# A change to a kernel

A Trainium2 kernel in Tile. Each change is traced through the code before it is run; then its result is given, and at the end why.

## The reference

~~~python
import numpy as np
import jax
import jax.numpy as jnp
def _softmax(x, axis=-1):
    return jax.nn.softmax(x, axis=axis)
def _gelu(x):
    return jax.nn.gelu(x, approximate=True)
def _silu(x):
    return jax.nn.silu(x)
def _sigmoid(x):
    return jax.nn.sigmoid(x)
def _layernorm(x, axis=-1, eps=1e-5):
    m = jnp.mean(x, axis=axis, keepdims=True)
    v = jnp.var(x, axis=axis, keepdims=True)
    return (x - m) / jnp.sqrt(v + eps)
def _scatter_add(tgt, idx, src, axis=0):
    return tgt.at[idx].add(src)
def _segment_sum(src, seg, n):
    return jax.ops.segment_sum(src, seg, n)
kernel_name = 'mk_conv_preact_d2_conv_nchw48_bc757a'
def setup_inputs(seed: int = 0):
    np.random.seed(seed)
    _w = jnp.asarray
    def _rec_inputs():
        import jax
        import jax.numpy as jnp
        _gk = jax.random.key(seed)
        x = -0.0004039 + 1 * jax.random.normal(jax.random.fold_in(_gk, 1), (32, 48, 64, 128), jnp.float32)
        return x
    x = _rec_inputs()
    def _L0_conv_setup():
        import jax, jax.numpy as jnp
        import numpy as np
        B, C, H, W = (32, 48, 64, 128)
        K = 5
        def _conv1d(x, w, b):
            y = jax.lax.conv_general_dilated(x, w, window_strides=(1,), padding=[(2, 2)], dimension_numbers=('NCH', 'OIH', 'NCH'))
            return y + b[None, :, None]
        key = jax.random.key(seed)
        ks = jax.random.split(key, 7)
        s = 0.02
        return {'x': jax.random.normal(ks[0], (B, C, H, W), dtype=jnp.float32), 'down_w': jax.random.normal(ks[1], (C, C, K), dtype=jnp.float32) * s, 'down_b': jax.random.normal(ks[2], (C,), dtype=jnp.float32) * s, 'right_w': jax.random.normal(ks[3], (C, C, K), dtype=jnp.float32) * s, 'right_b': jax.random.normal(ks[4], (C,), dtype=jnp.float32) * s, 'left_w': jax.random.normal(ks[5], (C, C, K), dtype=jnp.float32) * s, 'left_b': jax.random.normal(ks[6], (C,), dtype=jnp.float32) * s}
    _L0_conv_all = _L0_conv_setup()
    _L0_conv_in = {k: v for k, v in _L0_conv_all.items() if k in ('down_w', 'down_b', 'right_w', 'right_b', 'left_w', 'left_b', )}
    del _L0_conv_all
    def _L1_conv_setup():
        import jax, jax.numpy as jnp
        import numpy as np
        B, C, H, W = (32, 48, 64, 128)
        K = 5
        def _conv1d(x, w, b):
            y = jax.lax.conv_general_dilated(x, w, window_strides=(1,), padding=[(2, 2)], dimension_numbers=('NCH', 'OIH', 'NCH'))
            return y + b[None, :, None]
        key = jax.random.key(seed)
        ks = jax.random.split(key, 7)
        s = 0.02
        return {'x': jax.random.normal(ks[0], (B, C, H, W), dtype=jnp.float32), 'down_w': jax.random.normal(ks[1], (C, C, K), dtype=jnp.float32) * s, 'down_b': jax.random.normal(ks[2], (C,), dtype=jnp.float32) * s, 'right_w': jax.random.normal(ks[3], (C, C, K), dtype=jnp.float32) * s, 'right_b': jax.random.normal(ks[4], (C,), dtype=jnp.float32) * s, 'left_w': jax.random.normal(ks[5], (C, C, K), dtype=jnp.float32) * s, 'left_b': jax.random.normal(ks[6], (C,), dtype=jnp.float32) * s}
    _L1_conv_all = _L1_conv_setup()
    _L1_conv_in = {k: v for k, v in _L1_conv_all.items() if k in ('down_w', 'down_b', 'right_w', 'right_b', 'left_w', 'left_b', )}
    del _L1_conv_all
    return {
        "x": x,
        "L0_conv_down_w": _L0_conv_in["down_w"],
        "L0_conv_down_b": _L0_conv_in["down_b"],
        "L0_conv_right_w": _L0_conv_in["right_w"],
        "L0_conv_right_b": _L0_conv_in["right_b"],
        "L0_conv_left_w": _L0_conv_in["left_w"],
        "L0_conv_left_b": _L0_conv_in["left_b"],
        "L1_conv_down_w": _L1_conv_in["down_w"],
        "L1_conv_down_b": _L1_conv_in["down_b"],
        "L1_conv_right_w": _L1_conv_in["right_w"],
        "L1_conv_right_b": _L1_conv_in["right_b"],
        "L1_conv_left_w": _L1_conv_in["left_w"],
        "L1_conv_left_b": _L1_conv_in["left_b"],
    }
def reference(x, L0_conv_down_w, L0_conv_down_b, L0_conv_right_w, L0_conv_right_b, L0_conv_left_w, L0_conv_left_b, L1_conv_down_w, L1_conv_down_b, L1_conv_right_w, L1_conv_right_b, L1_conv_left_w, L1_conv_left_b):
    import jax
    import jax.numpy as jnp
    def _L0_conv_ref(x, down_w, down_b, right_w, right_b, left_w, left_b):
        import jax, jax.numpy as jnp
        import numpy as np
        B, C, H, W = (32, 48, 64, 128)
        K = 5
        def _conv1d(x, w, b):
            y = jax.lax.conv_general_dilated(x, w, window_strides=(1,), padding=[(2, 2)], dimension_numbers=('NCH', 'OIH', 'NCH'))
            return y + b[None, :, None]
        Bb, Cc, Hh, Ww = x.shape
        def step(w, b):
            def f(carry, inp):
                nxt = inp + _conv1d(carry, w, b)
                return (nxt, nxt)
            return f
        xs = jnp.moveaxis(x, 2, 0)
        d0 = xs[0]
        _, d_rest = jax.lax.scan(step(down_w, down_b), d0, xs[1:])
        D = jnp.concatenate([d0[None], d_rest], 0)
        seq = jnp.concatenate([D[Hh - 3::-1], D[Hh - 1:Hh]], 0)
        u0 = D[Hh - 1]
        _, u_rest = jax.lax.scan(step(down_w, down_b), u0, seq)
        U = jnp.concatenate([u0[None], u_rest], 0)[::-1]
        ws = jnp.moveaxis(jnp.moveaxis(U, 0, 2), 3, 0)
        r0 = ws[0]
        _, r_rest = jax.lax.scan(step(right_w, right_b), r0, ws[1:])
        R = jnp.concatenate([r0[None], r_rest], 0)
        l0 = R[Ww - 1]
        _, l_rest = jax.lax.scan(step(left_w, left_b), l0, R[Ww - 2::-1])
        L = jnp.concatenate([l0[None], l_rest], 0)[::-1]
        return jnp.moveaxis(L, 0, 3)
    def _L1_conv_ref(x, down_w, down_b, right_w, right_b, left_w, left_b):
        import jax, jax.numpy as jnp
        import numpy as np
        B, C, H, W = (32, 48, 64, 128)
        K = 5
        def _conv1d(x, w, b):
            y = jax.lax.conv_general_dilated(x, w, window_strides=(1,), padding=[(2, 2)], dimension_numbers=('NCH', 'OIH', 'NCH'))
            return y + b[None, :, None]
        Bb, Cc, Hh, Ww = x.shape
        def step(w, b):
            def f(carry, inp):
                nxt = inp + _conv1d(carry, w, b)
                return (nxt, nxt)
            return f
        xs = jnp.moveaxis(x, 2, 0)
        d0 = xs[0]
        _, d_rest = jax.lax.scan(step(down_w, down_b), d0, xs[1:])
        D = jnp.concatenate([d0[None], d_rest], 0)
        seq = jnp.concatenate([D[Hh - 3::-1], D[Hh - 1:Hh]], 0)
        u0 = D[Hh - 1]
        _, u_rest = jax.lax.scan(step(down_w, down_b), u0, seq)
        U = jnp.concatenate([u0[None], u_rest], 0)[::-1]
        ws = jnp.moveaxis(jnp.moveaxis(U, 0, 2), 3, 0)
        r0 = ws[0]
        _, r_rest = jax.lax.scan(step(right_w, right_b), r0, ws[1:])
        R = jnp.concatenate([r0[None], r_rest], 0)
        l0 = R[Ww - 1]
        _, l_rest = jax.lax.scan(step(left_w, left_b), l0, R[Ww - 2::-1])
        L = jnp.concatenate([l0[None], l_rest], 0)[::-1]
        return jnp.moveaxis(L, 0, 3)
    def _gn(v, G=16, eps=1e-5):
        B_, C_, H_, W_ = v.shape
        g = v.reshape(B_, G, C_ // G, H_, W_)
        m = jnp.mean(g, axis=(2, 3, 4), keepdims=True)
        s = jnp.var(g, axis=(2, 3, 4), keepdims=True)
        return ((g - m) / jnp.sqrt(s + eps)).reshape(v.shape)
    def _ln_c(v, eps=1e-6):
        m = jnp.mean(v, axis=1, keepdims=True)
        s = jnp.var(v, axis=1, keepdims=True)
        return (v - m) / jnp.sqrt(s + eps)
    def _ln_t(v, eps=1e-5):
        m = jnp.mean(v, axis=-1, keepdims=True)
        s = jnp.var(v, axis=-1, keepdims=True)
        return (v - m) / jnp.sqrt(s + eps)
    def _to_tokens(v):
        B_, C_, H_, W_ = v.shape
        return v.reshape(B_, C_, H_ * W_).transpose(0, 2, 1)
    def _from_tokens(t, like):
        B_, C_, H_, W_ = like.shape
        return t.transpose(0, 2, 1).reshape(B_, C_, H_, W_)
    x = x + _L0_conv_ref(_gn(x), L0_conv_down_w, L0_conv_down_b, L0_conv_right_w, L0_conv_right_b, L0_conv_left_w, L0_conv_left_b)
    x = x + _L1_conv_ref(_gn(x), L1_conv_down_w, L1_conv_down_b, L1_conv_right_w, L1_conv_right_b, L1_conv_left_w, L1_conv_left_b)
    return x
~~~

## The kernel

This version passes the check below.

~~~python
from contextlib import ExitStack
import concourse.bass as bass
import concourse.tile as tile
from concourse import mybir
from concourse._compat import with_exitstack
F32 = mybir.dt.float32
AF = mybir.ActivationFunctionType
ALU = mybir.AluOpType
C = 48
ODD = 64
P = ODD + C
TAPS = 5
GROUPS = 16
GN_EPS = 1e-5
G = 4
LANES = 2
NX = 3
DOWN, RIGHT, LEFT = range(3)
SIDES = (slice(0, C), slice(ODD, ODD + C))
@with_exitstack
def kernel_body(
    ctx: ExitStack,
    tc: tile.TileContext,
    x: bass.AP,
    w: bass.AP,
    bias: bass.AP,
    mask: bass.AP,
    out: bass.AP,
):
    nc = tc.nc
    B, _, H, W = x.shape
    HP, WP = H // 2, W // 2
    NCHAINS = B // G
    SEG = 512
    NSEG = HP * W // SEG
    cpool = ctx.enter_context(tc.tile_pool(name="cpool", bufs=1))
    carry_pool = ctx.enter_context(tc.tile_pool(name="carry", bufs=3))
    stat_pool = ctx.enter_context(tc.tile_pool(name="stat", bufs=3))
    dram = ctx.enter_context(tc.tile_pool(name="dram", bufs=1, space=bass.MemoryType.DRAM))
    ps_scan = ctx.enter_context(
        tc.tile_pool(name="ps_scan", bufs=3, space=bass.MemoryType.PSUM)
    )
    ps_stat = ctx.enter_context(
        tc.tile_pool(name="ps_stat", bufs=1, space=bass.MemoryType.PSUM)
    )
    w_sb = cpool.tile([P, 2, 3, 3, P], F32, tag="w_sb", name="w_sb")
    b_sb = cpool.tile([P, 2, 3], F32, tag="b_sb", name="b_sb")
    mask_sb = cpool.tile([P, P], F32, tag="mask_sb", name="mask_sb")
    xts = [cpool.tile([P, HP, W], F32, tag=f"x{i}", name=f"x{i}") for i in range(NX)]
    maps = [
        cpool.tile([P, G, WP, 2, HP], F32, tag=f"map{i}", name=f"map{i}")
        for i in range(LANES)
    ]
    lasts = [
        cpool.tile([P, G, WP], F32, tag=f"last{i}", name=f"last{i}") for i in range(LANES)
    ]
    mid = dram.tile([B, C, H, W], F32, tag="mid", name="mid")
    for i, t in enumerate(xts + maps):
        eng = nc.vector if i % 2 else nc.gpsimd
        eng.memset(t[32:64], 0.0)
    nc.scalar.dma_start(mask_sb, mask)
    nc.scalar.dma_start(b_sb, bias)
    nc.scalar.dma_start(w_sb, w)
    free_x = {"next": 0}
    def rows(ap: bass.AP, b: int, side: int) -> bass.AP:
        return ap[b].rearrange("c (q r) w -> r c q w", r=2)[side]
    def load_x(src: bass.AP, b: int) -> bass.AP:
        xt = xts[free_x["next"]]
        free_x["next"] = (free_x["next"] + 1) % NX
        for side in range(2):
            nc.sync.dma_start(xt[SIDES[side]], rows(src, b, side))
        return xt
    def store_x(dst: bass.AP, b: int, xt: bass.AP):
        for side in range(2):
            nc.sync.dma_start(rows(dst, b, side), xt[SIDES[side]])
    def add_scan(lane: int, j: int, xt: bass.AP):
        nc.gpsimd.tensor_tensor(
            xt, xt, maps[lane][:, j].rearrange("c p r q -> c q (p r)"), ALU.add
        )
    def stats(xt: bass.AP, key: str):
        def small(n, name):
            return stat_pool.tile([P, n], F32, tag=name, name=f"{name}_{key}")
        st = stat_pool.tile([P, NSEG, 6], F32, tag="st", name=f"st_{key}")
        flat = xt.rearrange("c q w -> c (q w)")
        for s in range(NSEG):
            nc.vector.bn_stats(st[:, s, :], flat[:, bass.ts(s, SEG)])
        mv = small(2, "mv")
        nc.vector.bn_aggr(mv, st.rearrange("c s k -> c (s k)"))
        ps = ps_stat.tile([P, 2], F32, tag="ps_stat", name=f"ps_stat_{key}")
        nc.tensor.matmul(ps[:, 0:1], mask_sb, mv[:, 0:1], start=True, stop=True)
        mean = small(1, "mean")
        nc.vector.tensor_copy(mean, ps[:, 0:1])
        dev = small(1, "dev")
        nc.vector.tensor_sub(dev, mv[:, 0:1], mean)
        sq = small(1, "sq")
        nc.vector.scalar_tensor_tensor(sq, dev, dev, mv[:, 1:2], ALU.mult, ALU.add)
        nc.tensor.matmul(ps[:, 1:2], mask_sb, sq, start=True, stop=True)
        var = small(1, "var")
        nc.vector.tensor_scalar(var, ps[:, 1:2], GN_EPS, None, ALU.add)
        std = small(1, "std")
        nc.scalar.activation(std, var, AF.Sqrt)
        r0 = small(1, "r0")
        nc.vector.reciprocal(r0, std)
        t0 = small(1, "t0")
        nc.vector.scalar_tensor_tensor(t0, var, r0, r0, ALU.mult, ALU.mult)
        t1 = small(1, "t1")
        nc.vector.tensor_scalar(t1, t0, -0.5, 1.5, ALU.mult, ALU.add)
        scale = small(1, "scale")
        nc.vector.tensor_mul(scale, r0, t1)
        offset = small(1, "offset")
        nc.vector.scalar_tensor_tensor(offset, mean, -1.0, scale, ALU.mult, ALU.mult)
        return scale, offset
    def normalize(lane: int, j: int, xt: bass.AP, scale: bass.AP, offset: bass.AP):
        view = xt.rearrange("c q (p r) -> c p r q", r=2)
        for hs in range(2):
            hsl = SIDES[hs]
            nc.scalar.activation(
                maps[lane][SIDES[0], j, :, hs, :],
                view[hsl, :, 0, :],
                AF.Identity,
                bias=offset[hsl],
                scale=scale[hsl],
            )
            nc.gpsimd.tensor_scalar(
                maps[lane][SIDES[1], j, :, hs, :],
                view[hsl, :, 1, :],
                scale[hsl],
                offset[hsl],
                ALU.mult,
                ALU.add,
            )
    def step(lane: int, layer: int, way: int, key: str, prev, inp, dst):
        n = prev.shape[2]
        ps = ps_scan.tile([P, G, n], F32, tag=f"ps{lane}", name=f"ps_{key}")
        wt = w_sb[:, layer, way]
        nc.tensor.matmul(ps, wt[:, 1], prev, start=True, stop=False)
        nc.tensor.matmul(
            ps[:, :, 1:n], wt[:, 0], prev[:, :, 0 : n - 1], start=False, stop=False
        )
        nc.tensor.matmul(
            ps[:, :, 0 : n - 1], wt[:, 2], prev[:, :, 1:n], start=False, stop=True
        )
        nc.vector.scalar_tensor_tensor(
            dst, ps, b_sb[:, layer, way : way + 1], inp, ALU.add, ALU.add
        )
    def place(lane: int, h: int, carry: bass.AP):
        q, hs = divmod(h, 2)
        for ws in range(2):
            nc.scalar.copy(maps[lane][SIDES[hs], :, :, ws, q], carry[SIDES[ws]])
    def scan(lane: int, layer: int, key: str, early):
        m, last = maps[lane], lasts[lane]
        def row(h):
            return m[:, :, :, h % 2, h // 2]
        def col(v):
            return m[:, :, v // 2, v % 2, :]
        for h in range(1, H):
            dst = row(h) if h < H - 1 else last
            step(lane, layer, DOWN, f"{key}d{h}", row(h - 1), row(h), dst)
            yield
        place(lane, H - 1, last)
        prev = last
        for h in range(H - 2, -1, -1):
            carry = carry_pool.tile(
                [P, G, WP], F32, tag=f"carry{lane}", name=f"carry_{key}u{h}"
            )
            inp = row(h - 1) if h else last
            step(lane, layer, DOWN, f"{key}u{h}", prev, inp, carry)
            place(lane, h, carry)
            prev = carry
            yield
        for v in range(1, W):
            step(lane, layer, RIGHT, f"{key}r{v}", col(v - 1), col(v), col(v))
            yield
        for v in range(W - 2, -1, -1):
            if v == 24:
                early()
            step(lane, layer, LEFT, f"{key}l{v}", col(v + 1), col(v), col(v))
            yield
    def run_lane(lane: int):
        m = maps[lane]
        chains = list(range(lane, NCHAINS, LANES))
        for ci, chain in enumerate(chains):
            b0 = chain * G
            if ci == 0:
                for j in range(G):
                    xt = load_x(x, b0 + j)
                    normalize(lane, j, xt, *stats(xt, f"{chain}a{j}"))
                    yield
            for layer in range(2):
                src = x if layer == 0 else mid
                loaded = []
                def early():
                    loaded.extend(load_x(src, b0 + j) for j in range(NX - 1))
                yield from scan(lane, layer, f"{chain}L{layer}", early)
                for j in range(G):
                    xt = loaded[j]
                    add_scan(lane, j, xt)
                    if layer == 0:
                        store_x(mid, b0 + j, xt)
                        yield
                        if len(loaded) < G:
                            loaded.append(load_x(src, b0 + len(loaded)))
                        yield
                        normalize(lane, j, xt, *stats(xt, f"{chain}b{j}"))
                        yield
                    else:
                        store_x(out, b0 + j, xt)
                        yield
                        if ci + 1 < len(chains):
                            nxt = load_x(x, chains[ci + 1] * G + j)
                            yield
                        if len(loaded) < G:
                            loaded.append(load_x(src, b0 + len(loaded)))
                        yield
                        if ci + 1 < len(chains):
                            normalize(
                                lane, j, nxt, *stats(nxt, f"{chains[ci + 1]}a{j}")
                            )
                            yield
    lanes = [run_lane(i) for i in range(LANES)]
    stagger = (2 * H + 2 * W) // LANES
    live = [True] * LANES
    tick = 0
    while any(live):
        for i in range(LANES):
            if live[i] and tick >= i * stagger:
                live[i] = next(lanes[i], "end") != "end"
        tick += 1
_WAYS = ("down", "right", "left")
def _weights(np, inputs):
    w = np.zeros((P, 2, 3, 3, P), np.float32)
    b = np.zeros((P, 2, 3), np.float32)
    for layer in range(2):
        for way, name in enumerate(_WAYS):
            taps = np.asarray(inputs[f"L{layer}_conv_{name}_w"]).transpose(2, 1, 0)
            bias = np.asarray(inputs[f"L{layer}_conv_{name}_b"])
            for so in range(2):
                b[SIDES[so], layer, way] = bias
                for si in range(2):
                    for d in range(3):
                        k = 2 * (d - 1) + si - so + TAPS // 2
                        if 0 <= k < TAPS:
                            w[SIDES[si], layer, way, d, SIDES[so]] = taps[k]
    return w, b
def _group_mask(np):
    group = np.full(P, -1)
    for s in SIDES:
        group[s] = np.arange(C) // (C // GROUPS)
    same = (group[:, None] == group[None, :]) & (group[:, None] >= 0)
    return np.where(same, np.float32(GROUPS / (2 * C)), np.float32(0))
def kernel(**inputs):
    import numpy as np
    import concourse.bacc as bacc
    from concourse.bass_utils import run_bass_kernel_spmd
    x = np.ascontiguousarray(inputs["x"])
    w, b = _weights(np, inputs)
    arrays = {"in_x": x, "in_w": w, "in_b": b, "in_mask": _group_mask(np)}
    nc = bacc.Bacc("TRN2", target_bir_lowering=False, num_devices=1)
    args = [
        nc.dram_tensor(name, a.shape, mybir.dt.from_np(a.dtype), kind="ExternalInput").ap()
        for name, a in arrays.items()
    ]
    args.append(nc.dram_tensor("out_0", x.shape, F32, kind="ExternalOutput").ap())
    with tile.TileContext(nc) as tc:
        kernel_body(tc, *args)
    r = run_bass_kernel_spmd(nc, [arrays], core_ids=[0])
    return r.results[0]["out_0"]
~~~

## The check

Each version is built for the chip and then run in the instruction-level simulator with its race detector on. The run must end, and the outputs must be finite and agree with the reference within bounds. A version can fail by a data race, a semaphore race, a deadlock, NaN or inf, wrong values, a read of memory that it has not written, or a refusal by the build. The simulator fills memory that was never written with NaN and refuses most reads of bytes that still belong to an earlier tile. Tile gives a tile its slot at its first write; tiles of one tag take their slots in the order in which the code first writes them, while other ready work may be reordered; a deadlock over slots is found when the kernel is built.

## Change 1, to the kernel above

~~~diff
--- before.py
+++ after.py
@@ -14,7 +14,7 @@
 GN_EPS = 1e-5
 G = 4
 LANES = 2
-NX = 3
+NX = 2
 DOWN, RIGHT, LEFT = range(3)
 SIDES = (slice(0, C), slice(ODD, ODD + C))
 @with_exitstack
@@ -34,8 +34,8 @@
     SEG = 512
     NSEG = HP * W // SEG
     cpool = ctx.enter_context(tc.tile_pool(name="cpool", bufs=1))
-    carry_pool = ctx.enter_context(tc.tile_pool(name="carry", bufs=3))
-    stat_pool = ctx.enter_context(tc.tile_pool(name="stat", bufs=3))
+    carry_pool = ctx.enter_context(tc.tile_pool(name="carry", bufs=2))
+    stat_pool = ctx.enter_context(tc.tile_pool(name="stat", bufs=2))
     dram = ctx.enter_context(tc.tile_pool(name="dram", bufs=1, space=bass.MemoryType.DRAM))
     ps_scan = ctx.enter_context(
         tc.tile_pool(name="ps_scan", bufs=3, space=bass.MemoryType.PSUM)
@@ -46,7 +46,10 @@
     w_sb = cpool.tile([P, 2, 3, 3, P], F32, tag="w_sb", name="w_sb")
     b_sb = cpool.tile([P, 2, 3], F32, tag="b_sb", name="b_sb")
     mask_sb = cpool.tile([P, P], F32, tag="mask_sb", name="mask_sb")
-    xts = [cpool.tile([P, HP, W], F32, tag=f"x{i}", name=f"x{i}") for i in range(NX)]
+    xts = [
+        [cpool.tile([P, HP, W], F32, tag=f"x{i}_{k}", name=f"x{i}_{k}") for k in range(NX)]
+        for i in range(LANES)
+    ]
     maps = [
         cpool.tile([P, G, WP, 2, HP], F32, tag=f"map{i}", name=f"map{i}")
         for i in range(LANES)
@@ -55,18 +58,16 @@
         cpool.tile([P, G, WP], F32, tag=f"last{i}", name=f"last{i}") for i in range(LANES)
     ]
     mid = dram.tile([B, C, H, W], F32, tag="mid", name="mid")
-    for i, t in enumerate(xts + maps):
+    for i, t in enumerate(maps + [xt for lane in xts for xt in lane]):
         eng = nc.vector if i % 2 else nc.gpsimd
         eng.memset(t[32:64], 0.0)
     nc.scalar.dma_start(mask_sb, mask)
     nc.scalar.dma_start(b_sb, bias)
     nc.scalar.dma_start(w_sb, w)
-    free_x = {"next": 0}
     def rows(ap: bass.AP, b: int, side: int) -> bass.AP:
         return ap[b].rearrange("c (q r) w -> r c q w", r=2)[side]
-    def load_x(src: bass.AP, b: int) -> bass.AP:
-        xt = xts[free_x["next"]]
-        free_x["next"] = (free_x["next"] + 1) % NX
+    def load_x(lane: int, src: bass.AP, b: int) -> bass.AP:
+        xt = xts[lane][b % G % NX]
         for side in range(2):
             nc.sync.dma_start(xt[SIDES[side]], rows(src, b, side))
         return xt
@@ -177,55 +178,39 @@
             step(lane, layer, LEFT, f"{key}l{v}", col(v + 1), col(v), col(v))
             yield
     def run_lane(lane: int):
-        m = maps[lane]
         chains = list(range(lane, NCHAINS, LANES))
+        for j in range(G):
+            b = chains[0] * G + j
+            xt = load_x(lane, x, b)
+            normalize(lane, j, xt, *stats(xt, f"x{b}"))
+            yield
         for ci, chain in enumerate(chains):
             b0 = chain * G
-            if ci == 0:
-                for j in range(G):
-                    xt = load_x(x, b0 + j)
-                    normalize(lane, j, xt, *stats(xt, f"{chain}a{j}"))
-                    yield
-            for layer in range(2):
-                src = x if layer == 0 else mid
-                loaded = []
+            for layer, (src, dst) in enumerate(((x, mid), (mid, out))):
+                tiles = []
+                def fetch():
+                    tiles.append(load_x(lane, src, b0 + len(tiles)))
                 def early():
-                    loaded.extend(load_x(src, b0 + j) for j in range(NX - 1))
+                    for _ in range(NX):
+                        fetch()
                 yield from scan(lane, layer, f"{chain}L{layer}", early)
                 for j in range(G):
-                    xt = loaded[j]
+                    xt, b = tiles[j], b0 + j
                     add_scan(lane, j, xt)
+                    store_x(dst, b, xt)
+                    yield
                     if layer == 0:
-                        store_x(mid, b0 + j, xt)
-                        yield
-                        if len(loaded) < G:
-                            loaded.append(load_x(src, b0 + len(loaded)))
-                        yield
-                        normalize(lane, j, xt, *stats(xt, f"{chain}b{j}"))
-                        yield
-                    else:
-                        store_x(out, b0 + j, xt)
-                        yield
-                        if ci + 1 < len(chains):
-                            nxt = load_x(x, chains[ci + 1] * G + j)
-                            yield
-                        if len(loaded) < G:
-                            loaded.append(load_x(src, b0 + len(loaded)))
-                        yield
-                        if ci + 1 < len(chains):
-                            normalize(
-                                lane, j, nxt, *stats(nxt, f"{chains[ci + 1]}a{j}")
-                            )
-                            yield
+                        normalize(lane, j, xt, *stats(xt, f"m{b}"))
+                    elif ci + 1 < len(chains):
+                        nb = chains[ci + 1] * G + j
+                        xt = load_x(lane, x, nb)
+                        normalize(lane, j, xt, *stats(xt, f"x{nb}"))
+                    if len(tiles) < G:
+                        fetch()
+                    yield
     lanes = [run_lane(i) for i in range(LANES)]
-    stagger = (2 * H + 2 * W) // LANES
-    live = [True] * LANES
-    tick = 0
-    while any(live):
-        for i in range(LANES):
-            if live[i] and tick >= i * stagger:
-                live[i] = next(lanes[i], "end") != "end"
-        tick += 1
+    while lanes:
+        lanes = [lane for lane in lanes if next(lane, "end") != "end"]
 _WAYS = ("down", "right", "left")
 def _weights(np, inputs):
     w = np.zeros((P, 2, 3, 3, P), np.float32)
~~~

### Trace

1. Hunks in order:
   - `NX = 2`: x tiles per lane.
   - `carry` and `stat` pools go from `bufs=3` to `bufs=2`; the PSUM pools are unchanged.
   - `xts` becomes a list of two lists, tags `x{i}_{k}`, four tiles of [112, 32, 128] F32.
   - The memset loop runs over `maps` first, then the flattened x tiles.
   - `load_x(lane, src, b)` picks `xts[lane][b % G % NX]`; the rotating index `free_x` goes.
   - `run_lane`: the prologue moves out of the chain loop, `loaded` becomes `tiles`, and `fetch` is called after normalize.
   - The driver loses its stagger; both lanes start together.

2. SBUF space per partition, in bytes, since one more x tile is large.
   - x: 4 × 32·128·4 = 65536. Maps: 2 × 4·64·2·32·4 = 131072. Sum 196608.
   - `w_sb`: 2·3·3·112·4 = 8064, giving 204672. `b_sb` 24 padded to 32, `mask_sb` 448: 205152.
   - `lasts`: 2 × 1024, giving 207200.
   - carry: 2 tags × 2 × 1024 = 4096, giving 211296.
   - stat: `NSEG` = 32·128/512 = 8, so `st` is 8·6·4 = 192. Eleven small tags (mv, mean, dev, sq, var, std, r0, t0, t1, scale, offset) at 32 each are 352. Two buffers: 1088, giving 212384.
   - The Trainium skill's SBUF page gives 224 KiB active less 16 KiB of descriptor scratch, so about 208 KiB, some 212,800 bytes. About 400 bytes remain. With the old `bufs=3` the sum would be 212384 + 2048 + 544 = 214976, too much; the two pool cuts are what make it fit. A few 32-byte constants of the builder would still fit, although their size is not in the printed lines. This closes with a thin margin.

3. Does `bufs=2` starve the carry chain? At u62, `prev` is `last` and carry A is written. At u61, `step` reads A and writes carry B. At u60, `step` reads B and writes a third carry, needing A's slot. A's accessors are the matmuls of u61 and `place(lane, 62, carry)`, both earlier in code and neither dependent on u60. At the last trip, u0, the slot of u2 is freed by u1's matmuls and `place(lane, 2, carry)`. Two slots suffice. Each lane has its own tag `carry{lane}`, so the other lane holds none of them.

4. Does `bufs=2` starve the statistics? `normalize(lane, j, xt, *stats(...))` runs without a yield between the two calls, so one key's tiles are all traced before the next key's. First writes per tag follow code order, so the earliest unfinished key always holds or can obtain its slots, and its own work needs nothing from later keys. `scale` and `offset` live until the ScalarE and GpSimd reads in `normalize`; a third key waits for these. `ps_stat` with `bufs=1` is freed by `nc.vector.tensor_scalar(var, ps[:, 1:2], ...)`. Its two starts use disjoint columns, each a single matmul with nothing to accumulate, and clearing bits leaves column 0's data intact. No cycle.

5. Are the gap partitions 48 to 63 written in every new tile? The flattened list is map0, map1, x0_0, x0_1, x1_0, x1_1. Each receives `eng.memset(t[32:64], 0.0)`, GpSimd on even positions and VectorE on odd. Loads then fill 0:48 and 64:112. Thus `bn_stats` over all 112 partitions finds initialised bytes. Rows 32 to 47 are overwritten later by the load, a write-after-write that Tile tracks. The `lasts` tiles get no memset, but `last` is written over all P at h = 63 before any read. Closed.

6. Slots in the prologue, lane 0: b = 0, 1, 2, 3 gives slots 0, 1, 0, 1. Image 2 enters slot 0 after image 0's `stats` and `normalize` in code order, so the DMA follows its ScalarE and GpSimd readers. Lane 1 starts with b = 4, and 4 % 4 % 2 = 0, in its own list.

7. Slots in layer 0, chain 0. `early()` at v = 24 calls `fetch` twice: `len(tiles)` is 0, then 1, so images 0 and 1 go to slots 0 and 1. Could the argument be evaluated after the append? No, `load_x` returns first.
   - j = 0: slot 0 gets the scan added, is stored to mid and normalised into map j = 0; then `fetch` loads image 2 into slot 0, after all those readers.
   - j = 1: the same in slot 1; image 3 follows.
   - j = 2: `tiles[2]` is slot 0, holding image 2. Length is 4, no fetch.
   - j = 3: slot 1, image 3.
   
   `add_scan` of j precedes normalize of j, and normalize touches only map index j, so the unread scan results for later j survive.

8. Slots in layer 1, with a following chain. `tiles[0]` and `tiles[1]` come from mid, stored in layer 0 before this `early`. At j = 0, slot 0 is added and stored to out; after the yield, `load_x(lane, x, nb)` with nb = 8 goes to 8 % 4 % 2 = 0, the slot just stored. Is live data lost? Image 1 sits in slot 1, and image 0 is finished once its store has read it. Normalise of image 8 goes to map 0, and then mid image 2 is fetched into slot 0. At j = 1, nb = 9 takes slot 1 likewise. At j = 2 and 3 the next-chain images overwrite slots whose mid image has been stored. The last chain skips this branch but still fetches images 2 and 3. Every x image is normalised before its slot is reused.

9. Do the closures see the right values? `fetch` reads `src`, `b0` and `tiles` when called, which always happens within the same layer iteration, either through `scan` or the j loop. `(x, mid), (mid, out)` supplies both source and destination. Assigning `xt` in the `elif` does not disturb `tiles`.

10. Ordering of the DMAs: a DMA that reads what an earlier DMA wrote needs its completion semaphore, by the Trainium skill's DMA page. The mid store and reload use one Tile-managed DRAM tile, and x tiles are also managed, so those dependencies are recorded by access. A store still reading a slot when the next load is traced is such a dependency as well. No manual semaphore exists to fall out of step.

11. The driver: `lanes = [lane for lane in lanes if next(lane, "end") != "end"]` advances each once per round; yields return None. Eight chains split 0,2,4,6 and 1,3,5,7, so all 32 images are handled. Without the stagger both lanes meet in their statistics phases, but the only shared resources are the stat tags, `ps_stat` and the queues, closed in step 4. PSUM banks: 2 tags × 3 plus 1 = 7 of 8. Scan arithmetic, weights and operands are unchanged, so no new engine restriction appears.

12. Forecast: no ordering or value fault follows. The riskiest new access is the next-chain load into the slot just stored, closed by `store_x(dst, b, xt)` preceding it and by the fixed `b % G % NX` parity. The remaining doubt is the SBUF margin of about 400 bytes, which would show as a build refusal; the sum says it fits.

Verdict before the run: it passes the check (chance of passing: 86 in 100).

### Result

The version passed the check.

## Why change 1 passed

A near version gave wrong values:

~~~text
output 0 (32, 48, 64, 128): relative error 1.027e+00 (under 2e-2 is asked for); farthest at (24, 34, 63, 55): -12.490327835083008 for 10.967466354370117
~~~

From that version to this one (the hunks that bear on the fault; 2 others are left out):

~~~diff
--- before.py
+++ after.py
@@ -15,5 +15,5 @@
 G = 4
 LANES = 2
-NX = 3
+NX = 2
 DOWN, RIGHT, LEFT = range(3)
 SIDES = (slice(0, C), slice(ODD, ODD + C))
@@ -47,5 +47,8 @@
     b_sb = cpool.tile([P, 2, 3], F32, tag="b_sb", name="b_sb")
     mask_sb = cpool.tile([P, P], F32, tag="mask_sb", name="mask_sb")
-    xts = [cpool.tile([P, HP, W], F32, tag=f"x{i}", name=f"x{i}") for i in range(NX)]
+    xts = [
+        [cpool.tile([P, HP, W], F32, tag=f"x{i}_{k}", name=f"x{i}_{k}") for k in range(NX)]
+        for i in range(LANES)
+    ]
     maps = [
         cpool.tile([P, G, WP, 2, HP], F32, tag=f"map{i}", name=f"map{i}")
@@ -62,10 +65,8 @@
     nc.scalar.dma_start(b_sb, bias)
     nc.scalar.dma_start(w_sb, w)
-    free_x = {"next": 0}
     def rows(ap: bass.AP, b: int, side: int) -> bass.AP:
         return ap[b].rearrange("c (q r) w -> r c q w", r=2)[side]
-    def load_x(src: bass.AP, b: int) -> bass.AP:
-        xt = xts[free_x["next"]]
-        free_x["next"] = (free_x["next"] + 1) % NX
+    def load_x(lane: int, src: bass.AP, b: int) -> bass.AP:
+        xt = xts[lane][b % G % NX]
         for side in range(2):
             nc.sync.dma_start(xt[SIDES[side]], rows(src, b, side))
@@ -178,44 +179,34 @@
             yield
     def run_lane(lane: int):
-        m = maps[lane]
         chains = list(range(lane, NCHAINS, LANES))
+        for j in range(G):
+            b = chains[0] * G + j
+            xt = load_x(lane, x, b)
+            normalize(lane, j, xt, *stats(xt, f"x{b}"))
+            yield
         for ci, chain in enumerate(chains):
             b0 = chain * G
-            if ci == 0:
-                for j in range(G):
-                    xt = load_x(x, b0 + j)
-                    normalize(lane, j, xt, *stats(xt, f"{chain}a{j}"))
-                    yield
-            for layer in range(2):
-                src = x if layer == 0 else mid
-                loaded = []
+            for layer, (src, dst) in enumerate(((x, mid), (mid, out))):
+                tiles = []
+                def fetch():
+                    tiles.append(load_x(lane, src, b0 + len(tiles)))
                 def early():
-                    loaded.extend(load_x(src, b0 + j) for j in range(NX - 1))
+                    for _ in range(NX):
+                        fetch()
                 yield from scan(lane, layer, f"{chain}L{layer}", early)
                 for j in range(G):
-                    xt = loaded[j]
+                    xt, b = tiles[j], b0 + j
                     add_scan(lane, j, xt)
+                    store_x(dst, b, xt)
+                    yield
                     if layer == 0:
-                        store_x(mid, b0 + j, xt)
-                        yield
-                        if len(loaded) < G:
-                            loaded.append(load_x(src, b0 + len(loaded)))
-                        yield
-                        normalize(lane, j, xt, *stats(xt, f"{chain}b{j}"))
-                        yield
-                    else:
-                        store_x(out, b0 + j, xt)
-                        yield
-                        if ci + 1 < len(chains):
-                            nxt = load_x(x, chains[ci + 1] * G + j)
-                            yield
-                        if len(loaded) < G:
-                            loaded.append(load_x(src, b0 + len(loaded)))
-                        yield
-                        if ci + 1 < len(chains):
-                            normalize(
-                                lane, j, nxt, *stats(nxt, f"{chains[ci + 1]}a{j}")
-                            )
-                            yield
+                        normalize(lane, j, xt, *stats(xt, f"m{b}"))
+                    elif ci + 1 < len(chains):
+                        nb = chains[ci + 1] * G + j
+                        xt = load_x(lane, x, nb)
+                        normalize(lane, j, xt, *stats(xt, f"x{nb}"))
+                    if len(tiles) < G:
+                        fetch()
+                    yield
     lanes = [run_lane(i) for i in range(LANES)]
     while lanes:
~~~

The place most likely to break is the lockstep driver, `while lanes:`. It removes the stagger, so both lanes reach `if v == 24` and call `early()` in the same round.

The near version has that driver but one ring of three tiles for both lanes, `xt = xts[free_x["next"]]`. Its eight prologue loads leave the index at 2. Lane 0's `early()` then takes tiles 2 and 0, and lane 1's takes 1 and 2. Lane 1's second load (image 5) overwrites lane 0's image 0 before `add_scan(lane, j, xt)` uses it. The x tiles are long-lived, so Tile orders the accesses but cannot know the contents are still wanted: the result is finite wrong values, not a race. The message fits: its farthest point is in batch 24, lane 0's j = 0 in its last chain.

Change 1 is kept right by `xt = xts[lane][b % G % NX]`. Each lane has two x tiles, and a slot is reloaded only after the last use of its image: an image fetched for the add has been added and stored, and in layer 0 also normalised, while a prologue or next-chain image has been normalised. The first passing kernel also shared the ring; `tick >= i * stagger`, with a stagger of 192, kept its lanes' load phases apart. The deciding rule comes from the code: a live image must not share its slot with another lane's load.

On a chip. No chip run of this version is shown, and a pass in the simulator leaves that open.

The trace in hindsight. Step 6 ("in its own list") and the slot traces of steps 7 and 8 decided it. Step 11 is false in "the only shared resources are the stat tags, `ps_stat` and the queues": `w_sb`, `b_sb`, `mask_sb` and `mid` are shared too. That does no harm, since the first three are only read after loading and the lanes touch different batches of `mid`. Step 11 also never asked what losing the stagger does to live x images under the old shared ring, which is the fault the near version met; step 12 named the next-chain load within a lane as riskiest instead. The counts recompute: 212384 of about 212,800 bytes, about 400 left, 214976 with the old pool depths. The pass settles the space and slot doubts as far as the build and simulator go.

To carry over. When a change lets two interleaved generators run in lockstep, count the images both hold at once against the tiles of any shared ring, because ordering by Tile does not keep a long-lived tile's old contents.
